# A change to a kernel

A Trainium2 kernel in raw Bass. Each change is traced through the code before it is run; then its result is given, and at the end why.

## The inputs

From the reference program:

~~~python
kernel_name = 'mk_sandwich_d1_jaxref_r8_a56e11'
_drawn_inputs = setup_inputs
def setup_inputs(seed: int=0):
    np.random.seed(seed)
    _w = jnp.asarray
    def _L0_attn_setup():
        import jax, jax.numpy as jnp
        import numpy as np
        DIM = 128
        BATCH = 4
        SEQ = 512
        key = jax.random.key(seed)
        ks = jax.random.split(key, 5)
        s = 1.0 / np.sqrt(DIM)
        x = jax.random.normal(ks[0], (BATCH, SEQ, DIM), dtype=jnp.float32)
        W_in = jax.random.uniform(ks[1], (DIM, DIM), jnp.float32, -s, s)
        b_in = jax.random.uniform(ks[2], (DIM,), jnp.float32, -s, s)
        W_out = jax.random.uniform(ks[3], (DIM, DIM), jnp.float32, -s, s)
        b_out = jax.random.uniform(ks[4], (DIM,), jnp.float32, -s, s)
        decay = jnp.float32(0.25)
        mix = jnp.float32(0.5)
        return {'x': x, 'W_in': W_in, 'b_in': b_in, 'W_out': W_out, 'b_out': b_out, 'decay': decay, 'mix': mix}
    _L0_attn_in = _L0_attn_setup()
    def _L0_ffn_setup():
        import jax, jax.numpy as jnp
        import numpy as np
        E = 8
        TOPK = 2
        D = 128
        F = 512
        B, S = (2, 64)
        def _gmm(x, W, expert_onehot):
            return jnp.einsum('te,td,edf->tf', expert_onehot, x, W)
        key = jax.random.key(seed)
        k1, k2, k3, k4, k5 = jax.random.split(key, 5)
        scale_d = 1.0 / np.sqrt(D)
        scale_f = 1.0 / np.sqrt(F)
        return {'inputs': jax.random.normal(k1, (B, S, D), jnp.float32), 'gate_kernel': jax.random.normal(k2, (D, E), jnp.float32) * scale_d, 'w0': jax.random.normal(k3, (E, D, F), jnp.float32) * scale_d, 'w1': jax.random.normal(k4, (E, D, F), jnp.float32) * scale_d, 'wo': jax.random.normal(k5, (E, F, D), jnp.float32) * scale_f}
    _L0_ffn_in = _L0_ffn_setup()
    _d = {'L0_attn_x': _L0_attn_in['x'], 'L0_attn_W_in': _L0_attn_in['W_in'], 'L0_attn_b_in': _L0_attn_in['b_in'], 'L0_attn_W_out': _L0_attn_in['W_out'], 'L0_attn_b_out': _L0_attn_in['b_out'], 'L0_attn_decay': _L0_attn_in['decay'], 'L0_attn_mix': _L0_attn_in['mix'], 'L0_ffn_gate_kernel': _L0_ffn_in['gate_kernel'], 'L0_ffn_w0': _L0_ffn_in['w0'], 'L0_ffn_w1': _L0_ffn_in['w1'], 'L0_ffn_wo': _L0_ffn_in['wo']}
    _x0 = _d['L0_attn_x']
    _d['L0_attn_x'] = jax.random.normal(jax.random.fold_in(jax.random.key(seed), 1), (8, 512, 128), dtype=_x0.dtype)
    del _x0
    return _d
def setup_inputs(seed=0):
    import zlib
    import numpy as np
    out = dict(_drawn_inputs(seed))
    spreads = {}
    factors = {}
    for name, (base, spread) in spreads.items():
        noise = np.random.default_rng([zlib.crc32(name.encode()), seed]).standard_normal(out[name].shape)
        drawn = base * np.exp(spread * noise) if base else spread * noise
        out[name] = jnp.asarray(drawn.astype(out[name].dtype))
    for name, factor in factors.items():
        out[name] = (out[name] * factor).astype(out[name].dtype)
    return out
~~~

## The kernel

This version passes the check below. Parts that the changes do not touch are left out, as marked.

~~~python
from contextlib import ExitStack
import concourse.bass as bass
from concourse import mybir
F32 = mybir.dt.float32
BF16 = mybir.dt.bfloat16
I32 = mybir.dt.int32
U32 = mybir.dt.uint32
ALU = mybir.AluOpType
ACT = mybir.ActivationFunctionType
AX = mybir.AxisListType
P = 128
B, S, D = 8, 512, 128
E, F, K = 8, 512, 2
T = B * S
G = S // P
FC = F // P
EPS = 1e-5
REGION = T + P
ROW = D + 3
TILES = T * K // P + E - 1
SPARE = TILES - T * K // P
# ... lines 22 to 24 left out
BIAS_ROWS = 96
# ... lines 26 to 36 left out
ROWS = 3
REST = 5
X_LOADS = 5
PAIRS = 4
# ... lines 41 to 46 stand in the diff
RANK_AT, TOTAL_AT, EARLY_AT = G * E, 2 * G * E, 2 * G * E + E
GROUPS = ((0, 2), (2, 4), (4, 6), (6, 7), (7, 8))
SD_GROUPS = ((0, 2), (2, 4), (4, 6), (6, 7), (7, 8))
def sandwich_kernel(nc, x_in, x_turned_in, w_in_turned_in, b_in_in, w_out_in, b_out_in, decay_in, mix_in,
                    gate_in, w0_in, w1_in, wo_in, out):
    ctx = ExitStack()
    with ctx:
        def sb(name, shape, dt=F32):
            return ctx.enter_context(nc.sbuf_tensor("sb_" + name, shape, dt))
        def sem(name):
            return ctx.enter_context(nc.semaphore(name))
        def pair(name, shape, dt=F32):
            return [sb(f"{name}{n}", shape, dt) for n in range(2)]
        expert_rows = nc.dram_tensor("expert_rows", [E * REGION + SPARE * P, ROW], F32)
# ... lines 61 to 64 left out
        w_out_wide = sb("w_out_wide", [P, WIDE])
        gate_w = sb("gate_w", [P, Z_WIDE])
        wide = sb("wide", [P, D + Z_WIDE])
        fold = wide[:, 0:WIDE]
        b_in = sb("b_in", [P, 1])
        b_col = sb("b_col", [P, 1])
        b_cols = sb("b_cols", [P, BIAS_ROWS])
        b_rows = sb("b_rows", [BIAS_ROWS, WIDE])
        b_part = [sb(f"b_part{n}", [BIAS_ROWS, WIDE], BF16) for n in range(3)]
        b_parts = sb("b_parts", [BIAS_ROWS, WIDE], BF16)
        b_rest, b_rest2 = (sb(n, [BIAS_ROWS, WIDE]) for n in ("b_rest", "b_rest2"))
        w_out = sb("w_out", [P, D])
        decay = sb("decay", [P, 1])
        mix = sb("mix", [P, 1])
# ... lines 79 to 84 left out
        ones_f = sb("ones_f", [P, P])
# ... lines 86 to 97 left out
        pad_row = sb("pad_row", [P, ROW])
# ... lines 99 to 174 left out
        bank = [ctx.enter_context(nc.psum_tensor(f"bank{n}", [P, 512], F32)) for n in range(8)]
        p_l1, p_l2 = bank[1:3]
        p_xeT = bank[0][:, 0:P]
        p_y = bank[4:6]
        p_gates, p_w_wide = bank[6][:, 0:Z_WIDE], bank[7][:, 0:WIDE]
# ... lines 180 to 186 stand in the diff
            half = p_halves(b)[j // (G // 2)]
            return half[:, j % (G // 2) * WIDE:(j % (G // 2) + 1) * WIDE]
        p_choice = bank[3]
        p_rank, p_total = p_choice[:, RANK_AT:TOTAL_AT], p_choice[:, TOTAL_AT:EARLY_AT]
# ... lines 191 to 197 stand in the diff
        s_gate_ps, s_gate_c, s_fold_ps, s_fold, s_split = (sem(n) for n in (
            "gate_ps", "gate_c", "fold_ps", "fold", "bias_split"))
        s_apart = sem("waited_apart")
        names_a = ("stats1 mv1 sd1 rs1 z_ps zs logits z_kept z_scaled turned_ps shifted mixed "
                   "hidden_ps hidden states attn_ps mean1 nm3 stats2 mv2 attn_square sd2 rs2 x1 "
                   "mean_square sd3 rs3 xn2 top8 gap choice onehot taken total tags "
                   "rank_ps place4 place count late2 late3 late_rs2 late_rs3")
        a = {n: sem("a_" + n) for n in names_a.split()}
        s_sent = [sem(f"rows_sent{n}") for n in range(ROWS)]
        rest = {n: sem("rest_" + n) for n in "stats mv sd rs mean".split()}
        s_early_sent = sem("early_rows_sent")
        s_spare, s_pads = sem("spare_rows"), sem("pads")
        s_b, s_table = sem("table_step"), sem("table")
        names_c = ("w0_now w1_now xeT_ps xeT l1_ps l2_ps silu gated y_ps y not_first y_pair "
                   "tanh signed y_weight")
        c = {n: sem("c_" + n) for n in names_c.split()}
        s_rows_in = [sem(f"tile_in{n}") for n in range(RING)]
        s_y_sent = [sem(f"y_sent{n}") for n in range(Y_SLOTS)]
        names_d = "out_end m stats mv sd rs nm normed normed_here normed_end out"
        d = {n: sem("d_" + n) for n in names_d.split()}
        s_pairs_in = [sem(f"pairs_in{n}") for n in range(len(GROUPS))]
        s_half_in = [sem(f"half_in{n}") for n in range(2)]
        s_out = sem("out_written")
# ... lines 221 to 234 left out
        def x_wide(b, j):
            return x[:, b * G + j, 0:WIDE]
        def z_tile(b, j):
            return x[:, b * G + j, WIDE:X_ROW]
# ... lines 239 to 242 left out
        def wait_logits(eng, b):
            eng.wait_ge(*((a["logits"], b + 1) if b < 2 else (a["z_kept"], b - 1)))
# ... lines 245 to 253 left out
        def batch_at(t, ahead):
            b, odd = divmod(t + ahead, STEP)
            return b + 1 if odd == 0 and FIRST_IN_SLOTS <= b + 1 < B else None
        block = ctx.enter_context(nc.Block())
        @block.sync
        def _(sp):
            tokens = x_in.rearrange("b (j p) d -> p (b j) d", p=P)
            def load_x(n, first, end):
                sp.dma_start(x[:, first * G:end * G, 0:D],
                             tokens[:, first * G:end * G]).then_inc(s_x[n], 16)
            def load_w(n, w):
                sp.dma_start(w_raw[:, n * WCOLS:(n + 1) * WCOLS].rearrange(
                    "p (e f) -> p e f", e=E), w.rearrange("e d f -> d e f")
                             ).then_inc(s_w_in[n], 16)
            def load_turned(n, first, end):
                sp.dma_start(x_turned[:, first * S:end * S],
                             x_turned_in[:, first * S:end * S]).then_inc(s_turned[n], 16)
            load_x(0, 0, 1)
            load_turned(0, 0, 1)
# ... lines 273 to 287 stand in the diff
                return sp.value_load(tile_row_i[0:1, t:t + 1], min_val=0,
                                     max_val=E * REGION + (SPARE - 1) * P)
            def load_tile(t, first):
                sp.dma_start(taken_rows[:, t % RING, :],
                             expert_rows[bass.ds(first, P), :]).then_inc(s_rows_in[t % RING], 16)
            for p in range(PHASES + 1):
                if p == PHASES:
                    sp.wait_ge(a["count"], B)
                    for e in range(E):
                        first = sp.value_load(pad_start_i[0:1, e:e + 1], min_val=e * REGION,
# ... lines 298 to 303 stand in the diff
                    sp.wait_ge(s_early_sent, EARLY_SENDS)
                for b in range(max(0, p - ROWS + 1), p + 1):
                    sp.wait_ge(s_sent[b % ROWS], sent_by(b))
                if p == PHASES:
                    sp.wait_ge(s_pads, 16 * E)
                    sp.wait_ge(s_spare, 16 * SPARE)
                for t in tiles_of_phase(p):
                    wait(sp, c["y_weight"], (t - RING) // PAIRS + 1)
                    wait(sp, c["xeT"], t - RING + 1)
                    load_tile(t, row_of_first if t == first_tile(p) else first_row(t))
            def wait_sent(tiles):
                for n in range(Y_SLOTS):
                    sp.wait_ge(s_y_sent[n], 16 * len(range(n, tiles, Y_SLOTS)))
            pairs = pair_rows[:].rearrange("(b p n) d -> p b (n d)", b=B, p=P)
            results = out.rearrange("b (j p) d -> p b j d", p=P)
            def load_pairs(g):
                first, end = GROUPS[g]
                sp.dma_start(pairs_of(first, end).rearrange("p (b n) -> p b n", b=end - first),
                             pairs[:, first:end]).then_inc(s_pairs_in[g], 16)
            def load_half(n):
                cols = pair_cols // 2
                first = pairs_in[B - 1][:, n * cols:(n + 1) * cols]
                sp.dma_start(first, pairs[:, B - 1, n * cols:(n + 1) * cols]
                             ).then_inc(s_half_in[n], 16)
            def write_out(g):
                first, end = GROUPS[g]
                sp.dma_start(results[:, first:end],
                             x[:, first * G:end * G, 0:D].rearrange("p (b j) d -> p b j d", j=G)
                             ).then_inc(s_out, 16)
            def write_half(n):
                sp.dma_start(results[:, B - 1, 2 * n:2 * n + 2],
# ... lines 335 to 341 left out
            sp.wait_ge(d["out"], 2)
# ... lines 343 to 346 left out
            sp.wait_ge(s_half_in[1], 16)
            sp.wait_ge(d["out"], 5)
            write_out(3)
            sp.wait_ge(d["out"], 6)
            write_out(1)
            sp.wait_ge(d["out"], 7)
            write_out(2)
            sp.wait_ge(d["out_end"], 1)
            write_half(1)
            sp.wait_ge(d["out_end"], 2)
            write_half(0)
            sp.wait_ge(s_out, 16 * (len(GROUPS) + 1))
        @block.gpsimd
        def _(pool):
# ... lines 361 to 363 left out
            pool.memset(ones_f[:], 1.0)
            pool.memset(ones_b[:], 1.0)
            pool.memset(pad_row[:], 0.0).then_inc(s_pool_step, 1)
            pool.wait_ge(s_pool_step, 1)
            pool.affine_select(out=ident, in_=ident, compare_op=ALU.not_equal, fill=1.0,
                               base=0, pattern=[[-1, P]], channel_multiplier=1)
            pool.affine_select(out=wide[:, 0:D], in_=wide[:, 0:D], compare_op=ALU.not_equal,
                               fill=1.0 - 1.0 / D, base=0, pattern=[[-1, P]],
                               channel_multiplier=1)
            pool.affine_select(out=before_b[:], in_=before_b[:], compare_op=ALU.is_gt, fill=0.0,
                               base=0, pattern=[[1, P]], channel_multiplier=-1)
            pool.memset(pad_row[:, D:D + 1], float(NO_PAIR))
            pool.iota(expert_i[:], pattern=[[1, E]], base=0, channel_multiplier=0)
            pool.iota(token2_i[:].rearrange("p (b j) -> p b j", b=B),
# ... lines 378 to 387 stand in the diff
                                   ALU.add).then_inc(a[f"late{k}"], 1)
                pool.wait_ge(a[f"late{k}"], late + 1)
                pool.tensor_tensor(rs[:], sd[:], minus_half[:].broadcast_to([P, G]),
                                   ALU.pow).then_inc(a[f"late_rs{k}"], 1)
            def rest_power():
                pool.wait_ge(rest["mv"], 1)
                pool.tensor_tensor(rest_sd[:], rest_mv[:, :, 1],
                                   eps[:].broadcast_to([P, (B - REST) * G]),
                                   ALU.add).then_inc(rest["sd"], 1)
                pool.wait_ge(rest["sd"], 1)
                pool.tensor_tensor(rest_rs[:], rest_sd[:],
                                   minus_half[:].broadcast_to([P, (B - REST) * G]),
                                   ALU.pow).then_inc(rest["rs"], 1)
            def split_bias():
                pool.wait_ge(s_const, 1)
                pool.wait_ge(s_fold, 1)
                pool.tensor_copy(b_part[0][:], b_rows[:]).then_inc(s_split, 1)
                pool.wait_ge(s_split, 1)
                pool.tensor_tensor(b_rest[:], b_rows[:], b_part[0][:],
                                   ALU.subtract).then_inc(s_split, 1)
                pool.wait_ge(s_split, 2)
                pool.tensor_copy(b_part[1][:], b_rest[:]).then_inc(s_split, 1)
                pool.wait_ge(s_split, 3)
                pool.tensor_tensor(b_rest2[:], b_rest[:], b_part[1][:],
                                   ALU.subtract).then_inc(s_split, 1)
                pool.wait_ge(s_split, 4)
# ... lines 414 to 422 stand in the diff
                j, k = n // K, n % K
                if n == 0:
# ... lines 425 to 428 left out
                pool.indirect_dma_start(
                    expert_rows[:, :],
# ... lines 431 to 457 left out
            def one_over_sd(g, first, end):
                pool.wait_ge(d["mv"], end)
                pool.tensor_tensor(
                    sd4[:, first * G:end * G], mv4[:, first * G:end * G, 1],
                    eps[:].broadcast_to([P, (end - first) * G]), ALU.add).then_inc(d["sd"], 1)
                pool.wait_ge(d["sd"], g + 1)
                pool.tensor_tensor(
                    rs4[:, first * G:end * G], sd4[:, first * G:end * G],
                    minus_half[:].broadcast_to([P, (end - first) * G]),
# ... lines 467 to 482 left out
            one_over_sd(3, *SD_GROUPS[3])
# ... lines 484 to 495 stand in the diff
                act.wait_ge(a["mv1"], b + 1)
                act.activation(sd1[b][:], mv1[b][:, :, 1], ACT.Sqrt,
                               bias=eps[:]).then_inc(a["sd1"], 1)
# ... lines 499 to 508 stand in the diff
                    last = act.activation(rows_of_half(b, h)[:, :, D:X_ROW], z_of_half(b, h),
                                          ACT.Copy)
                last.then_inc(a["z_kept"], 1)
# ... lines 512 to 522 left out
            def root3(b):
                act.wait_ge(a["mean_square"], b + 1)
                act.activation(sd3[b % 2][:], mean_square[b % 2][:], ACT.Sqrt,
                               bias=eps[:]).then_inc(a["sd3"], 1)
            def mean_of_x(b):
                act.wait_ge(a["mv1"], b + 1)
                act.activation(mean1[b][:], mv1[b][:, :, 0], ACT.Copy,
                               scale=-D ** -0.5).then_inc(a["mean1"], 1)
            def rest_means():
                act.wait_ge(rest["mv"], 1)
                act.activation(rest_mean[:], rest_mv[:, :, 0], ACT.Copy,
                               scale=-D ** -0.5).then_inc(rest["mean"], 1)
            def squares(b, first, end):
                if b < REST:
                    means, at = mean1[b], 0
                else:
                    means, at = rest_mean, (b - REST) * G
                if first == 0:
                    act.wait_ge(a["x1"], b + 1)
                    act.wait_ge(*((a["mean1"], b + 1) if b < REST else (rest["mean"], 1)))
                    wait(act, a["mean_square"], b)
                    wait(act, a["late_rs3"], b - ROOT3 - 1)
                for j in range(first, end):
                    last = act.activation(square[:, j, :], x_tile(b, j), ACT.Square, scale=D ** -0.5,
                                          bias=means[:, at + j:at + j + 1],
                                          accum_out=mean_square[b % 2][:, j:j + 1])
                if end == G:
                    last.then_inc(a["mean_square"], 1)
            def scale_z(b, first, end):
# ... lines 552 to 555 left out
                if first == 0:
                    act.wait_ge(*((a["rs1"], b + 1) if b < REST else (rest["rs"], 1)))
                    act.wait_ge(a["z_kept"], b - 1)
                for j in range(first, end):
                    last = act.activation(z_tile(b, j), z_tile(b, j), ACT.Copy,
# ... lines 561 to 563 left out
            def shift(b):
                act.wait_ge(s_const, 2)
                act.wait_ge(a["turned_ps"], b - TURNED_FROM + 1)
# ... lines 567 to 572 stand in the diff
                    act.wait_ge(a["mixed"], b - TURNED_FROM + 1)
                act.activation(hidden[b % 2], p_mixed[:] if b < TURNED_FROM else mixed[b % 2],
                               ACT.Relu, bias=b_in[:]).then_inc(a["hidden"], 1)
            def normalise3(b, first, end):
                n, to = b % 2, row[b % ROWS]
                if first == 0:
# ... lines 579 to 582 left out
                    act.activation(to[:, :, D], token2_f[:, b * G:(b + 1) * G], ACT.Copy)
                    act.wait_ge(a["nm3"], b + 1)
                for j in range(first, end):
                    act.activation(to[:, j, 0:D], x_tile(b, j), ACT.Identity,
                                   scale=rs3[n][:, j:j + 1],
                                   bias=nm3[n][:, j:j + 1]).then_inc(a["xn2"], 1)
            def a_slot(t, part):
# ... lines 590 to 593 left out
                if part == 0:
                    if to_shift[0] is not None:
                        shift(to_shift[0])
                    if to_relu[0] is not None and to_relu[0] > FIRST_IN_SLOTS:
# ... lines 598 to 602 left out
                    if squares_next is not None:
                        squares(squares_next, 2, 3)
# ... lines 605 to 624 left out
            def first_part(t):
                if is_tile(t):
                    act.wait_ge(c["xeT_ps"], t + 1)
                    act.activation(xeT[t % 2][:], p_xeT, ACT.Copy).then_inc(c["xeT"], 1)
            def gate_curve(t):
                if is_tile(t):
                    act.wait_ge(c["l1_ps"], t + 1)
                    act.activation(silu[t % 2][:], p_l1[:], ACT.Silu).then_inc(c["silu"], 1)
            chunks = {}
            def chunk_of(t):
                if not is_tile(t):
                    return
                if t == 0:
                    act.wait_ge(s_w_in[0], 16)
                for p in range(PHASES + 1):
                    if t == first_tile(p):
                        act.wait_ge(s_table, p + 1)
                chunks[t] = act.value_load(tile_chunk_i[0:1, t:t + 1], min_val=0,
                                           max_val=(E - 1) * FC)
            def fetch_w0(t):
                if not is_tile(t):
                    return
                act.activation(w0_now[t % 2][:].rearrange("p (c f) -> p c f", f=D),
                               w_raw_chunks[:, bass.ds(chunks[t], FC), :],
                               ACT.Copy).then_inc(c["w0_now"], 1)
            def take_y(t):
                if is_tile(t):
# ... lines 652 to 656 left out
                    act.activation(y_rows[t % Y_SLOTS][:], p_y[t % 2][:, 0:D], ACT.Copy,
# ... lines 658 to 681 left out
            def normalise_last():
                act.wait_ge(d["nm"], len(SD_GROUPS))
                for n in range((B - 1) * G, (B - 1) * G + G // 2):
# ... lines 685 to 696 stand in the diff
            root1(2)
            mean_of_x(0)
# ... lines 699 to 726 stand in the diff
            for k, s, t in slots():
                first_part(t)
# ... lines 729 to 735 left out
                chunk_of(t + 1)
# ... lines 737 to 755 left out
        def _(dve):
# ... lines 757 to 761 left out
            dve.memset(b_parts[:], 0.0)
# ... lines 763 to 767 left out
            def constants():
                dve.wait_ge(s_pool_const, 1)
                dve.tensor_scalar(region_b[:], expert_i[:], float(REGION), None, ALU.mult)
# ... lines 771 to 780 stand in the diff
                dve.tensor_scalar(band_part[:], ident_wide[:, 0:P + 1], one_minus_mix[:], None,
                                  ALU.mult).then_inc(s_band, 1)
                dve.wait_ge(s_band, 1)
# ... lines 784 to 789 stand in the diff
                                  ALU.mult)
            def mean_var(k, b, mv, of):
                wait_apart(dve, a[f"stats{k}"], b + 1 - (ROOT2 if k == 2 else 0))
                n = b % len(mv)
                for j in range(G):
                    last = dve.bn_aggr(mv[n][:, j, :], of[n][:, j, :])
# ... lines 796 to 809 left out
            def scale_half(b, h):
                rs = rs1[b][:, 2 * h:2 * h + 2, None].broadcast_to([P, 2, D])
                if b < 2:
                    dve.wait_ge(a["z_ps"], 2 * b + h + 1)
                    of = z_of_half(b, h)[:, :, E:]
                else:
                    dve.wait_ge(a["z_kept"], b - 1)
                    of = rows_of_half(b, h)[:, :, WIDE:]
                dve.tensor_tensor(rows_of_half(b, h)[:, :, WIDE:], of, rs,
                                  ALU.mult).then_inc(a["zs"], 1)
# ... lines 820 to 823 left out
            def keep_logits(b):
                for h in range(2):
                    last = dve.tensor_copy(rows_of_half(b, h)[:, :, D:WIDE],
# ... lines 827 to 854 left out
            def residual(b):
# ... lines 856 to 861 left out
                last.then_inc(a["x1"], 1)
            def offset3(b):
# ... lines 864 to 869 left out
                dve.scalar_tensor_tensor(out=nm3[b % 2][:], in0=means, scalar=-1.0,
                                         in1=rs3[b % 2][:], op0=ALU.mult,
                                         op1=ALU.mult).then_inc(a["nm3"], 1)
            def top(b):
                n = b % 2
                wait_apart(dve, a["x1"], b + 1)
# ... lines 876 to 903 left out
            def tags(b):
                n, to = b % 2, row[b % ROWS]
# ... lines 906 to 911 left out
                dve.tensor_tensor(to[:, :, D + 2], gap[n][:], rs3[n][:],
                                  ALU.mult).then_inc(a["tags"], 1)
            def put(b):
                n = b % 2
                dve.wait_ge(a["rank_ps"], b + 1)
                dve.tensor_tensor(
                    place4[n][:].rearrange("p k j e -> p k (j e)"),
                    onehot[n][:].rearrange("p k j e -> p k (j e)"),
                    p_rank[:, None, :].broadcast_to([P, K, G * E]),
                    ALU.mult).then_inc(a["place4"], 1)
                if b == 1:
                    dve.tensor_scalar(early_i[:], p_early,
                                      0.0, None, ALU.add)
                elif b == B - 3:
                    dve.tensor_scalar(count5_i[:], p_total,
                                      float(P - 1), None, ALU.add)
                elif b == B - 2:
                    dve.tensor_scalar(count6_i[:], p_total,
                                      float(P - 1), None, ALU.add)
                elif b == B - 1:
                    dve.tensor_tensor(pad_start_i[:], p_total,
                                      region_f[:], ALU.add)
                dve.tensor_scalar(count_i[n][:], p_total,
                                  float(P - 1 if b == B - 1 else 0), None,
                                  ALU.add).then_inc(a["count"], 1)
                dve.wait_ge(a["place4"], b + 1)
                with nc.allow_low_precision("whole numbers below 2 ** 24"):
                    dve.tensor_reduce(place[b % ROWS][:], place4[n][:], axis=AX.X,
                                      op=ALU.add).then_inc(a["place"], 1)
# ... lines 941 to 1018 left out
                done["last"] = signal(dve.tensor_copy(first_c[:, 0:E], used[:, 0:E]))
# ... lines 1020 to 1106 left out
                done["last"] = signal(dve.tensor_scalar(last_c[:, 2 * E:], tiles_i[:], float(P),
                                                        None, ALU.mult))
# ... lines 1109 to 1174 left out
            def times_gate_curve(t):
                if is_tile(t):
                    dve.wait_ge(c["silu"], t + 1)
                    dve.wait_ge(c["l2_ps"], t + 1)
                    dve.tensor_tensor(gated[t % 2][:], p_l2[:], silu[t % 2][:],
                                      ALU.mult).then_inc(c["gated"], 1)
            chunks = {}
            def chunk_of(t):
                if not is_tile(t):
                    return
                if t == 0:
                    dve.wait_ge(s_w_in[1], 16)
                for p in range(PHASES + 1):
                    if t == first_tile(p):
                        dve.wait_ge(s_table, p + 1)
                chunks[t] = dve.value_load(tile_chunk_i[0:1, t:t + 1], min_val=0,
                                           max_val=(E - 1) * FC)
            def fetch_w1(t):
                if not is_tile(t):
                    return
                dve.tensor_copy(w1_now[t % 2][:].rearrange("p (c f) -> p c f", f=D),
                                w_raw_chunks[:, bass.ds(chunks[t] + W_CHUNKS, FC), :]).then_inc(c["w1_now"], 1)
            def pairs_of_tiles(t):
# ... lines 1198 to 1213 left out
                dve.scalar_tensor_tensor(
                    out=signed[:, 0:n], in0=not_first[:, 0:n], scalar=-0.5,
                    in1=tanh_gap[group % 2][:, 0:n], op0=ALU.add,
                    op1=ALU.mult).then_inc(c["signed"], 1)
# ... lines 1218 to 1244 left out
            def offset(g):
                first, end = SD_GROUPS[g]
                dve.wait_ge(d["rs"], g + 1)
                dve.scalar_tensor_tensor(out=nm4[:, first * G:end * G],
                                         in0=mv4[:, first * G:end * G, 0], scalar=-1.0,
                                         in1=rs4[:, first * G:end * G], op0=ALU.mult,
                                         op1=ALU.mult).then_inc(d["nm"], 1)
            def normalise4(g, b, first, end):
                dve.wait_ge(d["nm"], g + 1)
                for n in range(b * G + first, b * G + end):
                    last = dve.tensor_scalar(sums(n), sums(n), rs4[:, n:n + 1], nm4[:, n:n + 1],
                                             ALU.mult, ALU.add)
# ... lines 1257 to 1283 left out
            def start1(b):
                sums1(b)
                mean_var(1, b, mv1, stats1)
            def start2(b):
                sums2(b)
# ... lines 1289 to 1299 stand in the diff
            start1(2)
            residual(0)
            top(0)
            choice(0)
            choose(0)
            offset3(0)
# ... lines 1306 to 1313 stand in the diff
            choose(1)
            offset3(1)
            put(1)
            tags(1)
            scan(2)
            scale_z(3)
# ... lines 1320 to 1338 stand in the diff
                elif t == 2:
                    use_tiles(1)
# ... lines 1341 to 1348 left out
                chunk_of(t + 1)
                times_gate_curve(t - 1)
                fetch_w1(t + 1)
# ... lines 1352 to 1417 left out
        def _(pe):
            pe.wait_ge(s_pool_step, 1)
            def fold_gates():
                pe.wait_ge(s_gate_w, 16 * 2)
# ... lines 1422 to 1428 stand in the diff
                          stop=True).then_inc(s_fold_ps, 1)
            def times_folded(b):
                if b == 0:
# ... lines 1432 to 1439 stand in the diff
                        at = (b * G + 2 * h + j) * P
                        last = pe.matmul(p_z(b)[h][:, j * Z_WIDE:(j + 1) * Z_WIDE],
                                         x_turned[:, at:at + P], wide[:, D:], start=True,
                                         stop=True)
                    last.then_inc(a["z_ps"], 1)
            def mix_and_turn(b):
                if b == 0:
                    pe.wait_ge(s_band, 2)
                else:
                    pe.wait_ge(a["hidden"], b)
                pe.matmul(p_mixed[:], zero_b[:], ones_b[0:1, None, :].broadcast_to([1, G, P]),
                          start=True, stop=False)
                for j in range(G):
                    if j % 2 == 0:
                        pe.wait_ge(a["zs"], 2 * b + j // 2 + 1)
                    n = P + 1 if j < G - 1 else P
                    last = pe.matmul(p_mixed[:, j * P:j * P + n], z_tile(b, j), band[:, 0:n],
                                     start=False, stop=(j == G - 1))
                last.then_inc(a["hidden_ps"], 1)
            def turn(b):
                pe.wait_ge(a["z_scaled"], b - TURNED_FROM + 1)
                pe.wait_ge(a["x1"], b)
                for j in range(G):
                    last = pe.transpose(p_turned[:, j * P:(j + 1) * P], z_tile(b, j), ident)
                last.then_inc(a["turned_ps"], 1)
# ... lines 1465 to 1478 stand in the diff
                pe.wait_ge(a["states"], b + 1)
                for j in range(G):
                    last = pe.matmul(p_attn(b, j), states[b % 2][:, j * P:(j + 1) * P],
                                     w_out_wide[:], start=False, stop=(j % (G // 2) == 1))
                last.then_inc(a["attn_ps"], 1)
            def ranks(b):
                n = b % 2
                pe.wait_ge(a["total"], b + 1)
                if b == 0:
                    pe.wait_ge(a["logits"], 2)
                else:
                    pe.wait_ge(a["count"], b)
                pe.matmul(p_total, ones_b[:], taken[1 - n][:, G, :], start=True, stop=True)
                if b == 1:
                    for j in (0, 1, G):
                        pe.matmul(p_early, ones_b[:], taken[n][:, j, :], start=(j == 0),
                                  stop=(j == G))
                pe.matmul(p_rank, before_b[:],
                          taken[n][:, 0:G, :].rearrange("p j e -> p (j e)"), start=True,
                          stop=False)
                for j in range(G - 1):
                    pe.matmul(p_rank[:, (j + 1) * E:G * E], ones_b[:],
                              taken[n][:, j:j + 1, :].broadcast_to([P, G - 1 - j, E]),
                              start=False, stop=False)
                pe.matmul(p_rank, ones_b[0:1, :],
                          region_b[0:1, None, :].broadcast_to([1, G, E]), start=False,
                          stop=False)
                pe.matmul(p_rank, ones_b[:],
                          taken[n][:, G:G + 1, :].broadcast_to([P, G, E]), start=False,
                          stop=True).then_inc(a["rank_ps"], 1)
# ... lines 1509 to 1529 left out
            def chunk_of(t):
                if is_tile(t):
                    for p in range(PHASES + 1):
                        if t == first_tile(p):
                            pe.wait_ge(s_table, p + 1)
                    chunks[t] = pe.value_load(tile_chunk_i[0:1, t:t + 1], min_val=0,
                                              max_val=(E - 1) * FC)
            def two_layers(t):
# ... lines 1538 to 1542 left out
                layer(p_l1, xeT[n][:], w0_now[n]).then_inc(c["l1_ps"], 1)
# ... lines 1544 to 1546 left out
            def last_layer(t):
                if not is_tile(t):
                    return
                if t == 0:
                    pe.wait_ge(s_w_in[2], 16)
                    pe.wait_ge(a["x1"], 3)
# ... lines 1553 to 1561 left out
                last.then_inc(c["y_ps"], 1)
            def fill(bank, n):
# ... lines 1564 to 1601 stand in the diff
                a_slot(t, 1)
_INS = ["L0_attn_x", "x_turned", "w_in_turned", "L0_attn_b_in", "L0_attn_W_out", "L0_attn_b_out",
# ... lines 1604 to 1624 left out
~~~

## The check

Each version is built for the chip and then run in the instruction-level simulator with its race detector on. The run must end, and the outputs must be finite and agree with the reference within bounds. A version can fail by a data race, a semaphore race, a deadlock, NaN or inf, wrong values, a read of memory that it has not written, or a refusal by the build. The simulator fills memory that was never written with NaN and refuses most reads of bytes that still belong to an earlier tile.

## Change 1, to the kernel above

~~~diff
--- before.py
+++ after.py
@@ -41,6 +41,7 @@
 ROOT2, ROOT3 = 3, 3
 FIRST_IN_SLOTS = 3
 TURNED_FROM = 4
+SPARE_PHASE = 3
 WIDE = D + E
 Z_WIDE = E + D
 X_ROW = D + E + D
@@ -180,7 +181,8 @@
         p_b_wide = bank[7][0:BIAS_ROWS, WIDE:2 * WIDE]
         p_turned, p_mixed = bank[6], bank[5]
         def p_z(b):
-            return (bank[2], bank[3]) if b == 1 else (bank[0], bank[1])
+            return {1: (bank[2], bank[3]), 5: (bank[2], bank[4]), 7: (bank[2], bank[4])}.get(
+                b, (bank[0], bank[1]))
         def p_halves(b):
             return (bank[2], bank[4]) if b == 1 else (bank[6], bank[7])
         def p_attn(b, j):
@@ -191,7 +193,8 @@
         p_early = p_choice[:, EARLY_AT:EARLY_AT + E]
         s_x = [sem(f"x_in{n}") for n in range(X_LOADS)]
         s_turned = [sem(f"x_turned_in{n}") for n in range(X_LOADS)]
-        s_gate_w, s_small = sem("gate_and_w_in"), sem("small_in")
+        s_gate_w, s_mix, s_small, s_b_in = (sem(n) for n in (
+            "gate_and_w_in", "mix_in", "small_in", "b_in_in"))
         s_band, s_b_cols = sem("band"), sem("b_cols")
         s_w_in = [sem("w0_in"), sem("w1_in"), sem("wo_in")]
         s_pool_const, s_pool_step, s_const = sem("pool_const"), sem("pool_step"), sem("const")
@@ -273,15 +276,15 @@
             sp.dma_start(gate_w[:, 0:E], gate_in).then_inc(s_gate_w, 16)
             load_x(1, 1, 2)
             load_turned(1, 1, 2)
-            sp.wait_ge(s_small, 16 * 5)
+            sp.wait_ge(s_gate_w, 16 * 2)
             load_x(2, 2, 3)
             load_turned(2, 2, 3)
             load_x(3, 3, 4)
             load_turned(3, 3, 4)
-            load_x(4, 4, B)
             load_turned(4, 4, B)
             load_w(0, w0_in)
             load_w(1, w1_in)
+            load_x(4, 4, B)
             sp.dma_start(w_raw[:, 2 * WCOLS:].rearrange("p (e c n) -> p e c n", e=E, c=FC),
                          wo_in.rearrange("e (c p) n -> p e c n", p=P)).then_inc(s_w_in[2], 16)
             def first_row(t):
@@ -298,6 +301,12 @@
                                               max_val=e * REGION + T)
                         sp.dma_start(expert_rows[bass.ds(first, P), :],
                                      pad_row[:]).then_inc(s_pads, 16)
+                if p == SPARE_PHASE:
+                    sp.wait_ge(s_pool_const, 1)
+                    for n in range(SPARE):
+                        first = E * REGION + n * P
+                        sp.dma_start(expert_rows[first:first + P, :],
+                                     pad_row[:]).then_inc(s_spare, 16)
                 sp.wait_ge(s_table, p + 1)
                 row_of_first = first_row(first_tile(p))
                 if p == 0:
@@ -378,10 +387,6 @@
                       pattern=[[K * S, B], [K, G]], base=0, channel_multiplier=K * G)
             pool.iota(tile_i[:], pattern=[[P, LAST_TILES]], base=0,
                       channel_multiplier=0).then_inc(s_pool_const, 1)
-            pool.wait_ge(s_pool_const, 1)
-            for n in range(SPARE):
-                first = E * REGION + n * P
-                pool.dma_start(expert_rows[first:first + P, :], pad_row[:]).then_inc(s_spare, 16)
             def late_power(k, late, b, ready, variance, sd, rs):
                 pool.wait_ge(*ready)
                 pool.tensor_tensor(sd[:], variance, eps[:].broadcast_to([P, G]),
@@ -414,9 +419,9 @@
                 pool.tensor_copy(b_part[2][:], b_rest2[:]).then_inc(s_split, 1)
                 pool.wait_ge(s_split, 5)
                 for n in range(3):
-                    last = pool.tensor_copy(b_parts[32 * n:32 * n + 1, :],
-                                            b_part[n][32 * n:32 * n + 1, :])
-                last.then_inc(s_split, 1)
+                    pool.tensor_copy(b_parts[32 * n:32 * n + 1, :],
+                                     b_part[n][32 * n:32 * n + 1, :]).then_inc(s_split, 1)
+                pool.wait_ge(s_split, 8)
             def send_row(b, n):
                 if not is_batch(b):
                     return
@@ -484,12 +489,12 @@
         @block.scalar
         def _(act):
             act.dma_start(gate_w[:, E:], w_in_turned_in).then_inc(s_gate_w, 16)
+            for to, of, s in ((mix, mix_in, s_mix), (decay, decay_in, s_small)):
+                act.dma_start(to[:], of.rearrange("(o n) -> o n", o=1).broadcast_to(
+                    [P, 1])).then_inc(s, 16)
+            act.dma_start(b_col[:], b_out_in.rearrange("(p o) -> p o", o=1)).then_inc(s_small, 16)
             act.dma_start(w_out[:], w_out_in).then_inc(s_small, 16)
-            for to, of in ((mix, mix_in), (decay, decay_in)):
-                act.dma_start(to[:], of.rearrange("(o n) -> o n", o=1).broadcast_to(
-                    [P, 1])).then_inc(s_small, 16)
-            act.dma_start(b_col[:], b_out_in.rearrange("(p o) -> p o", o=1)).then_inc(s_small, 16)
-            act.dma_start(b_in[:], b_in_in.rearrange("(p o) -> p o", o=1)).then_inc(s_small, 16)
+            act.dma_start(b_in[:], b_in_in.rearrange("(p o) -> p o", o=1)).then_inc(s_b_in, 16)
             act.wait_ge(s_const, 1)
             act.activation(unused[:], eps[:], ACT.Sqrt)
             def root1(b):
@@ -499,10 +504,6 @@
             def folded_gates():
                 act.wait_ge(s_gate_ps, 1)
                 act.activation(wide[:, D:], p_gates, ACT.Copy).then_inc(s_gate_c, 1)
-            def folded_weights():
-                act.wait_ge(s_fold_ps, 1)
-                act.activation(w_out_wide[:], p_w_wide, ACT.Copy)
-                act.activation(b_rows[:], p_b_wide, ACT.Copy).then_inc(s_fold, 1)
             def keep_z(b):
                 act.wait_ge(a["z_ps"], 2 * b + 2)
                 for h in range(2):
@@ -567,6 +568,8 @@
                 act.activation(shifted[b % 2][:, 1:S], p_turned[:, 0:S - 1], ACT.Copy,
                                scale=one_minus_mix[:]).then_inc(a["shifted"], 1)
             def relu(b):
+                if b == 0:
+                    act.wait_ge(s_b_in, 16)
                 if b < TURNED_FROM:
                     act.wait_ge(a["hidden_ps"], b + 1)
                 else:
@@ -685,12 +688,10 @@
                     last = act.activation(sums(n), sums(n), ACT.Identity,
                                           scale=rs4[:, n:n + 1], bias=nm4[:, n:n + 1])
                 last.then_inc(d["normed_end"], 1)
+            root1(0)
             folded_gates()
-            root1(0)
-            folded_weights()
             relu(0)
             root1(1)
-            keep_z(2)
             squares2(0)
             root2(0)
             relu(1)
@@ -699,28 +700,29 @@
             squares(0, 0, G)
             root3(0)
             normalise3(0, 0, G)
-            keep_z(3)
+            keep_z(2)
             mean_of_x(1)
             squares2(1)
             root2(1)
+            keep_z(3)
             relu(2)
             root1(3)
             squares(1, 0, G)
             root3(1)
             normalise3(1, 0, G)
             keep_z(4)
+            keep_z(5)
             mean_of_x(2)
             squares2(2)
             root2(2)
-            keep_z(5)
+            keep_z(6)
             relu(3)
-            keep_z(6)
+            squares(2, 0, G)
+            root3(2)
+            keep_z(7)
             root1(4)
             mean_of_x(3)
             mean_of_x(4)
-            keep_z(7)
-            squares(2, 0, G)
-            root3(2)
             act.activation(unused[:], eps[:], ACT.Silu)
             chunk_of(0)
             fetch_w0(0)
@@ -771,10 +773,8 @@
                 dve.tensor_scalar(region_f[:], expert_i[:], float(REGION), None, ALU.mult)
                 dve.tensor_copy(token2_f[:], token2_i[:])
                 dve.tensor_copy(tile_f[:], tile_i[:])
-            def small_weights():
-                dve.wait_ge(s_small, 16 * 5)
-                dve.tensor_scalar(b_cols[:], ones_f[:, 0:BIAS_ROWS], b_col[:], None,
-                                  ALU.mult).then_inc(s_b_cols, 1)
+            def bands():
+                dve.wait_ge(s_mix, 16)
                 dve.tensor_scalar(one_minus_mix[:], mix[:], -1.0, 1.0, ALU.mult,
                                   ALU.add).then_inc(s_const, 1)
                 dve.wait_ge(s_const, 2)
@@ -784,6 +784,14 @@
                 dve.scalar_tensor_tensor(out=band[:], in0=ident_wide[:, 1:P + 2], scalar=mix[:],
                                          in1=band_part[:], op0=ALU.mult,
                                          op1=ALU.add).then_inc(s_band, 1)
+            def bias_columns():
+                dve.wait_ge(s_small, 16 * 3)
+                dve.tensor_scalar(b_cols[:], ones_f[:, 0:BIAS_ROWS], b_col[:], None,
+                                  ALU.mult).then_inc(s_b_cols, 1)
+            def folded_weights():
+                dve.wait_ge(s_fold_ps, 1)
+                dve.tensor_copy(w_out_wide[:], p_w_wide)
+                dve.tensor_copy(b_rows[:], p_b_wide).then_inc(s_fold, 1)
             def decays():
                 dve.tensor_scalar(decay_row[:].rearrange("p (j n) -> p j n", j=G),
                                   ones_f[:, None, :].broadcast_to([P, G, P]), decay[:], None,
@@ -1289,11 +1297,13 @@
                 mean_var(2, b, mv2, stats2)
             constants()
             start1(0)
-            small_weights()
+            bands()
             scale_z(0)
             keep_logits(0)
+            bias_columns()
             decays()
             start1(1)
+            folded_weights()
             scan(0)
             scale_z(1)
             keep_logits(1)
@@ -1306,8 +1316,8 @@
             put(0)
             tags(0)
             scan(1)
+            start1(3)
             scale_z(2)
-            start1(3)
             residual(1)
             top(1)
             choice(1)
@@ -1320,19 +1330,19 @@
             table_start(0)
             table_end(0)
             use_tiles(0)
-            start1(4)
             residual(2)
-            chunk_of(0)
-            fetch_w1(0)
             top(2)
             choice(2)
             choose(2)
             offset3(2)
+            put(2)
             tags(2)
+            start1(4)
             inverse(1, 4, REST, sd1, rs1)
+            chunk_of(0)
+            fetch_w1(0)
             for k, s, t in slots():
                 if t == 0:
-                    put(FIRST_IN_SLOTS - 1)
                     table_start(1)
                 elif t == 1:
                     table_end(1)
@@ -1422,7 +1432,7 @@
                 pe.matmul(p_gates, wide[:, 0:D], gate_w[:], start=True,
                           stop=True).then_inc(s_gate_ps, 1)
             def fold_weights():
-                pe.wait_ge(s_small, 16 * 5)
+                pe.wait_ge(s_small, 16 * 3)
                 pe.matmul(p_w_wide, w_out[:], fold, start=True, stop=True)
                 pe.wait_ge(s_b_cols, 1)
                 pe.matmul(p_b_wide, b_cols[:], fold, start=True,
@@ -1432,8 +1442,12 @@
                     pe.wait_ge(s_gate_c, 1)
                 elif b == 2:
                     pe.wait_ge(a["logits"], 1)
-                elif b > 2:
+                elif b == 5:
+                    pe.wait_ge(a["x1"], 2)
+                elif b in (3, 4):
                     pe.wait_ge(a["z_kept"], b - 2)
+                elif b > 5:
+                    pe.wait_ge(a["z_kept"], b - 3)
                 pe.wait_ge(s_turned[min(b, X_LOADS - 1)], 16)
                 for h in range(2):
                     for j in (0, 1):
@@ -1465,14 +1479,19 @@
             def times_w_out(b):
                 if b == 0:
                     pe.wait_ge(s_fold, 1)
-                    pe.wait_ge(s_split, 6)
                 elif b == 1:
+                    pe.wait_ge(s_split, 8)
                     pe.wait_ge(a["logits"], 2)
                 elif b < TURNED_FROM:
                     pe.wait_ge(a["x1"], 1 if b == 2 else b)
                 else:
                     pe.wait_ge(a["mixed"], b - TURNED_FROM + 1)
                 for half in p_halves(b):
+                    if b == 0:
+                        pe.matmul(half[:, 0:2 * WIDE], ones_f[0:1, :],
+                                  b_rows[0:1, None, :].broadcast_to([1, G // 2, WIDE]),
+                                  start=True, stop=False)
+                        continue
                     pe.matmul(half[:, 0:2 * WIDE], ones_b[0:BIAS_ROWS, :],
                               b_parts[:, None, :].broadcast_to([BIAS_ROWS, G // 2, WIDE]),
                               start=True, stop=False)
@@ -1564,38 +1583,38 @@
                 for _ in range(n):
                     pe.matmul(bank[:], ones_b[:], ones_b[:, None, :].broadcast_to([P, FC, P]),
                               start=True, stop=True)
-            fill(bank[4], 8)
+            fill(bank[4], 9)
             pe.wait_ge(s_pool_const, 1)
             fold_gates()
+            fill(bank[4], 1)
             times_folded(0)
+            mix_and_turn(0)
             fold_weights()
             times_folded(1)
-            mix_and_turn(0)
-            times_folded(2)
             times_w_out(0)
             mix_and_turn(1)
-            times_folded(3)
+            times_folded(2)
             ranks(0)
             times_w_out(1)
+            times_folded(3)
             mix_and_turn(2)
             times_folded(4)
             ranks(1)
+            times_folded(5)
             times_w_out(2)
-            times_folded(5)
+            times_folded(6)
             mix_and_turn(3)
-            times_folded(6)
             times_folded(7)
+            ranks(2)
+            pe.wait_ge(a["z_kept"], B - 2)
+            fill(p_l1, 10)
             for k, s, t in slots():
                 if is_tile(t - 1):
                     pe.wait_ge(c["xeT"], t)
-                if t == 0:
-                    pe.wait_ge(a["z_kept"], B - 2)
                 turn_tile(t)
                 if t == 0:
                     fill(p_l1, 2)
                 two_layers(t - 1)
-                if t == 0:
-                    ranks(FIRST_IN_SLOTS - 1)
                 a_slot(t, 0)
                 chunk_of(t)
                 last_layer(t - 2)
~~~

### Trace

1. The diff, in order.
 - `SPARE_PHASE = 3` is added.
 - `p_z(5)` and `p_z(7)` move to banks 2 and 4.
 - `s_small` is divided: `s_mix` 16, `s_b_in` 16, `s_small` 48 (decay, b_col, w_out).
 - SP waits `s_gate_w` 32, issues `load_x(4)` after two weight loads, and sends the spare rows itself.
 - Pool loses its spare DMAs and a wait. The three `b_parts` copies each increment `s_split`, to 8.
 - ACT is reordered, and `folded_weights` moves to DVE.
 - DVE: `small_weights` becomes `bands` and `bias_columns`; `start1(3)`, `start1(4)`, `put(2)`, `chunk_of(0)` and `fetch_w1(0)` move.
 - PE: new waits in `times_folded`, an fp32 bias for batch 0, a new order, `ranks(2)` before the slots, and more fills.

2. Can the new banks of `p_z` be overwritten while read? `z_kept` counts `keep_z(2)` as 1 up to `keep_z(7)` as 6.
 - z(3) and z(4) wait 1 and 2, so `keep_z(2)` and `keep_z(3)` have left banks 0 and 1.
 - z(5) writes banks 2 and 4, last used by `p_halves(1)`. It waits `a["x1"]` 2, the end of `residual(1)`, whose root depends on ACT's `squares2(1)`.
 - z(6) waits 3, so `keep_z(4)` is done with banks 0 and 1.
 - z(7) waits 4, so `keep_z(5)` is done with banks 2 and 4.
 The PE calls run 0 to 7 in order, so `z_ps >= 2 * b + 2` still names the right batch.

3. What follows on those banks? `turn_tile(0)` uses bank 0, `p_l1` bank 1, `p_l2` bank 2, `p_y` banks 4 and 5. All come after `pe.wait_ge(a["z_kept"], B - 2)`, which is 6. On ACT, `relu(3)` precedes `keep_z(7)`, so the last reader of bank 5 is covered too. `fill(p_l1, 10)` sits after that wait. The earlier fills of bank 4 precede every real user, all on PE.

4. Folded weights on DVE. `tensor_copy(w_out_wide[:], p_w_wide)` and the copy to `b_rows` each take one PSUM input of bank 7 after `s_fold_ps` 1. Meanwhile PE writes banks 2 and 3 in `times_folded(1)`; its next bank 7 write, `times_w_out(0)`, waits `s_fold` 1. `fold` includes the gate columns that ACT writes; `s_gate_c` was waited in `times_folded(0)`, earlier on PE.

5. Is the batch 0 bias the same number? Every row of `p_b_wide` is the same product, since `b_cols` repeats one column 96 times. The old form adds three bf16 parts from rows 0, 32 and 64; the new form multiplies `ones_f[0:1, :]`, [1,128], by `b_rows[0:1]` as [1,2,136], giving 272 fp32 columns in one bank. Both operands are fp32. `start=True, stop=False` opens the group as before, and `continue` skips only the second bias. `ones_f` was set by Pool ahead of `s_pool_const`, on which PE waits before any of this.

6. Split bias. The last three copies touch partitions 0, 32 and 64, which belong to different Q7 cores; the Trainium skill's GPSIMD page says consecutive Pool instructions are no barrier between cores. Each now increments: 5 + 3 = 8. PE's `wait_ge(s_split, 8)` at batch 1 therefore needs all three. Batch 0 no longer reads `b_parts`; batches 2 and up follow on PE.

7. Small inputs. `bands` reads `mix` after `s_mix` 16. `bias_columns` waits 48, so `decays` just after it has its operand. `fold_weights` waits 48 for `w_out`. `relu(0)` waits `s_b_in`, and later relus follow it on ACT. No printed wait for `16 * 5` remains.

8. Spare rows. SP waits `s_pool_const` before reading `pad_row`, the same wait Pool used. Seven DMAs raise `s_spare` to 112, awaited at `p == PHASES`. Would phase 3 exist? The line setting `PHASES` is left out, but the last phase waits `a["count"]` B and batches up to `p`, which fits 7. The Pool wait removed guarded only these DMAs among the printed lines; `split_bias` waits `s_const` and `s_fold` itself.

9. Deadlock, first part. ACT `root1(0)` needs `mv1` 1 from DVE's `start1(0)`, which needs only x. `folded_gates` then frees `times_folded(0)`. DVE runs `bands`, `scale_z(0)`, `keep_logits(0)`, `bias_columns`. PE `mix_and_turn(0)` has `s_band` 2 and `zs` 2, then `fold_weights` has `s_b_cols`. DVE `folded_weights` is released; ACT `relu(0)` has `hidden_ps` 1, freeing `scan(0)`. `times_w_out(0)` then has `states` 1.

10. Middle. `mix_and_turn(1)` needs `scale_z(1)`, whose root is `root1(1)`, ahead of `squares2(0)`. z(2) is issued before `ranks(0)`. ACT reaches `keep_z(2)` after `normalise3(0)`, which needs `offset3(0)`; that needs nothing later on PE. `put(0)` gets `rank_ps` 1, `scan(1)` gives `states` 2 to `times_w_out(1)`. z(3) gets `z_kept` 1. DVE `start1(3)` then `scale_z(2)` release `mix_and_turn(2)`. `squares2(1)` has `attn_ps` 2, `keep_z(3)` has `z_ps` 8, and z(4) proceeds.

11. Last part. `ranks(1)` needs `choose(1)`, after `residual(1)`, also the `x1` 2 that z(5) awaits. `scan(2)`, behind `put(1)` on DVE, feeds `times_w_out(2)`. ACT passes `keep_z(4)` at `z_ps` 10 and `keep_z(5)` at 12; `squares2(2)` has `attn_ps` 3; `keep_z(6)` has 14. `relu(3)` needs `mix_and_turn(3)`, whose `scale_z(3)` follows `scan(2)`. z(7) and `ranks(2)` follow. `squares(2)` and `root3(2)` serve `offset3(2)`; `put(2)` has `rank_ps` 3. `root1(4)` waits for `start1(4)`, which DVE reaches after `tags(2)`; DVE waits on `root1(4)` only afterwards, in `inverse`. No cycle.

12. Does early `put(2)` lose data? It writes `count_i[0]` and `place[2]` before `table_start(1)`, the same relative order, and after `table_start(0)`. `ranks(2)` waits `a["count"]` 2, so bank 3 has been read by `put(1)`. `choose(2)` overwrites `taken[0]` after `put(1)` saw `rank_ps` 2, so `ranks(1)` is done with it. `choose(3)` comes in the slots after `put(2)`.

13. Late `load_x(4)` raises `s_x[4]` with no wait ahead of it but `s_gate_w`. It fills columns 0:D of x while `keep_z` writes from D up: disjoint.

14. Weighing. No fault was met. The riskiest new access is z(5) and z(7) in banks 2 and 4, closed by `pe.wait_ge(a["x1"], 2)` and `pe.wait_ge(a["z_kept"], b - 3)`. Residual doubt lies in left-out lines. The forecast is a pass.

Verdict before the run: it passes the check (chance of passing: 87 in 100).

### Result

The version passed the check. It also gave the right result on a Trainium2 chip.

## Why change 1 passed

A near version failed with a data race:

~~~text
RaceCondition: Single-core race (core 0)
READ(sb_b_in) without proper synchronization with prior op WRITE(sb_b_in) that updates small_in to 64, but this READ only waited on small_in >= 0. The prior op is SDMA packets on HWDGE queue of Activation (qActDynamicHW) engines 0,1,2,3,4,5,6,7,8,9,10,11,12,13,14,15 (#5 on engine 0).
Prior Instruction I-2000 : ACT DMACopy out=[dt.float32@sb_b_in_set:[[1, 128], [1, 1]]] in=[dt.float32@in_L0_attn_b_in_set:[[1, 128], [1, 1]]] queue=qActDynamicHW mode=Copy oob_is_err=True cce_op=AluOpType.bypass single_packet=False ant_dge_precooked=True  update:S[small_in]+=16
[cut]
~~~

From that version to this one (the hunks that bear on the fault; 2 others are left out):

~~~diff
--- before.py
+++ after.py
@@ -194,5 +194,6 @@
         s_x = [sem(f"x_in{n}") for n in range(X_LOADS)]
         s_turned = [sem(f"x_turned_in{n}") for n in range(X_LOADS)]
-        s_gate_w, s_mix, s_small = sem("gate_and_w_in"), sem("mix_in"), sem("small_in")
+        s_gate_w, s_mix, s_small, s_b_in = (sem(n) for n in (
+            "gate_and_w_in", "mix_in", "small_in", "b_in_in"))
         s_band, s_b_cols = sem("band"), sem("b_cols")
         s_w_in = [sem("w0_in"), sem("w1_in"), sem("wo_in")]
@@ -494,5 +495,5 @@
             act.dma_start(b_col[:], b_out_in.rearrange("(p o) -> p o", o=1)).then_inc(s_small, 16)
             act.dma_start(w_out[:], w_out_in).then_inc(s_small, 16)
-            act.dma_start(b_in[:], b_in_in.rearrange("(p o) -> p o", o=1)).then_inc(s_small, 16)
+            act.dma_start(b_in[:], b_in_in.rearrange("(p o) -> p o", o=1)).then_inc(s_b_in, 16)
             act.wait_ge(s_const, 1)
             act.activation(unused[:], eps[:], ACT.Sqrt)
@@ -568,4 +569,6 @@
                                scale=one_minus_mix[:]).then_inc(a["shifted"], 1)
             def relu(b):
+                if b == 0:
+                    act.wait_ge(s_b_in, 16)
                 if b < TURNED_FROM:
                     act.wait_ge(a["hidden_ps"], b + 1)
@@ -783,5 +786,5 @@
                                          op1=ALU.add).then_inc(s_band, 1)
             def bias_columns():
-                dve.wait_ge(s_small, 16 * 4)
+                dve.wait_ge(s_small, 16 * 3)
                 dve.tensor_scalar(b_cols[:], ones_f[:, 0:BIAS_ROWS], b_col[:], None,
                                   ALU.mult).then_inc(s_b_cols, 1)
@@ -1430,5 +1433,5 @@
                           stop=True).then_inc(s_gate_ps, 1)
             def fold_weights():
-                pe.wait_ge(s_small, 16 * 4)
+                pe.wait_ge(s_small, 16 * 3)
                 pe.matmul(p_w_wide, w_out[:], fold, start=True, stop=True)
                 pe.wait_ge(s_b_cols, 1)
~~~

The easiest break is `b_in`, the bias operand of `relu(0)`, loaded by DMA. In the kernel before the change, `relu(0)` was ordered behind that load indirectly. ACT ran `folded_weights()` first, and its `s_fold_ps` came from PE after `s_small` reached 80. DVE's `small_weights()` also waited for 80 before the bands and `scale_z(0)`.

The change removes both paths. PE now runs `mix_and_turn(0)` before `fold_weights()`. DVE runs `bands()`, which waits for no load but `s_mix`, and `scale_z(0)` before `bias_columns()`. So `hidden_ps` 1 implies nothing about `s_small`.

The near version had that gap. Its message names a read of `sb_b_in` that "only waited on small_in >= 0" against the DMA that "updates small_in to 64". The printed part of the message does not name the reading instruction. The only printed read of `b_in` is the bias in `relu`, and the repair that passed adds its one wait for this load in `relu(0)`.

This version gives the load its own `s_b_in` and puts `act.wait_ge(s_b_in, 16)` in `relu(0)`. Later relus follow on ACT. The remaining loads on `s_small` total 48, matching `16 * 3`.

The rule comes from the message and from the Trainium skill's DMA page: landing is known only from the full completion count, and issuing from the consumer's own engine orders nothing. The near version on a chip is not run.

The trace in hindsight. Step 7 decided it: "`relu(0)` waits `s_b_in`, and later relus follow it on ACT". It did not trace how the removed waits had ordered `b_in` before.

Step 6 is false in "which belong to different Q7 cores": cores count from the operand's start partition, so each one-row copy runs on the first core. The count 5 + 3 = 8 holds.

Step 9 is false in "which needs only x": `constants()` comes first on DVE and waits `s_pool_const`.

Steps 2, 8, 10, 11 and 12 lean on left-out bodies such as `choose`, `squares2` and `inverse`, or on the `PHASES` line. The pass settles those doubts for the simulator; the chip run gave the right result.

To carry over. When a change splits a shared DMA semaphore or reorders engines, list every loaded tensor and find, for its first reader on each engine, a wait that still reaches that load's full completion count, including tensors formerly covered through another engine's wait.
